# A change to a kernel

A Trainium2 kernel in Tile for eight cores. Each change is traced through the code before it is run; then its result is given, and at the end why.

## The inputs

From the reference program:

~~~python
kernel_name = 'mk_adaln_d1_jaxref_r8_e7a46e'
~~~

The reference program's inputs, by name, type and shape, before any split over the cores:

~~~text
L0_attn_x: bfloat16 [4, 512, 256]
L0_attn_wq: bfloat16 [2048, 256]
L0_attn_wk: bfloat16 [2048, 256]
L0_attn_wv: bfloat16 [2048, 256]
L0_attn_wo: bfloat16 [256, 2048]
L0_attn_q_norm_w: bfloat16 [128]
L0_attn_k_norm_w: bfloat16 [128]
L0_attn_rope_cos: bfloat16 [256, 64]
L0_attn_rope_sin: bfloat16 [256, 64]
L0_ffn_gate_weight: bfloat16 [64, 256]
L0_ffn_Wg: bfloat16 [64, 176, 256]
L0_ffn_Wu: bfloat16 [64, 176, 256]
L0_ffn_Wd: bfloat16 [64, 256, 176]
L0_ffn_Sg: bfloat16 [352, 256]
L0_ffn_Su: bfloat16 [352, 256]
L0_ffn_Sd: bfloat16 [256, 352]
L0_c: bfloat16 [4, 256]
L0_wmod: bfloat16 [256, 1536]
~~~

## The kernel

This version passes the check below. Parts that the changes do not touch are left out, as marked.

~~~python
from contextlib import ExitStack
import numpy as np
import concourse.bass as bass
from concourse import mybir
from concourse.replica_groups import get_cc_xor_peer_info
BF = mybir.dt.bfloat16
F = mybir.dt.float32
H = mybir.dt.float16
R = mybir.dt.float32r
U32 = mybir.dt.uint32
I32 = mybir.dt.int32
ALU = mybir.AluOpType
AF = mybir.ActivationFunctionType
AX = mybir.AxisListType
PSUM = bass.MemoryType.PSUM
DRAM = bass.MemoryType.DRAM
GROUPS = [list(range(8))]
C3 = ("core_a", "core_b", "hbm")
C2 = ("core_a", "core_b")
def input_shard_spec():
    return {
        "L0_attn_x": (C2, None, None),
        "L0_attn_wq": ("hbm", None),
        "L0_attn_wk": ("hbm", None),
        "L0_attn_wv": ("hbm", None),
        "L0_attn_wo": (None, "hbm"),
        "L0_ffn_Wg": (C3, None, None),
        "L0_ffn_Wu": (C3, None, None),
        "L0_ffn_Wd": (C3, None, None),
        "L0_c": (C2, None),
    }
def _tables():
    q = np.arange(768)
    c, e = q % 96, q // 96
    je = np.arange(128)
    ee, jj = je % 8, je // 8
    t = {}
    match = ee[:, None] == e[None, :]
    t["crow"] = np.where(match, c[None, :], -1)
    t["match8"] = (ee[:, None] == np.arange(8)[None, :]) * 1.0
    t["c95"] = np.where(t["match8"] > 0, 95.0, -1.0)
    t["lexcl"] = ((ee[:, None] == ee[None, :]) & (jj[:, None] < jj[None, :])) * 1.0
    selo = np.zeros((128, 6, 128))
    for x in q[c == 95]:
        m, p = divmod(x, 128)
        selo[p, m, ee == e[x]] = 1
    t["selo"] = selo
    t["mask16"] = (jj[:, None] == np.arange(16)[None, :]) * 1.0
    f = {}
    f["is95"] = (c.reshape(6, 128).T == 95) * 4096.0
    f["mb"] = (je[:, None] >= 80) * 1.0
    f["ms"] = (je[:, None] >= 32) * 1.0
    eq = e.reshape(6, 128).T
    et = np.zeros((128, 6, 120))
    for m in range(6):
        et[np.arange(128), m, 56 + eq[:, m]] = 1
    rows = np.concatenate([np.arange(2048), c])[None]
# ... lines 58 to 63 left out
def kernel(tc, ins, outs):
    nc = tc.nc
    V, A, G, T, S = nc.vector, nc.scalar, nc.gpsimd, nc.tensor, nc.sync
    I = {k.replace("L0_attn_", "").replace("L0_ffn_", "").replace("L0_", ""): v[:] for k, v in ins.items()}
# ... lines 68 to 78 left out
    with ExitStack() as top:
        P = top.enter_context(tc.sbuf_pool(name="P", bufs=1))
        DR = top.enter_context(tc.tile_pool(name="DR", bufs=1, space=DRAM))
        def sb(shape, dt, name):
            return P.tile(shape, dt, name=name)
        PX = top.enter_context(tc.sbuf_pool(name="PX", bufs=2))
        att = ExitStack()
        W = att.enter_context(tc.sbuf_pool(name="W", bufs=1))
        x_sb = W.tile([128, 4, 256], BF, name="x_sb")
        x_r = x_d.rearrange("(j p) d -> p j d", p=128)
        S.dma_start(out=x_sb[:], in_=x_r)
# ... lines 90 to 93 left out
        def load_T(w):
            wT[w] = W.tile([128, 2, 1024], BF, name=w + "T")
            S.dma_start_transpose(wT[w][:], I[w])
# ... lines 97 to 99 left out
        S.dma_start(out=wmod[:, :, 0:512], in_=wm_d[:, :, 0:512])
        load_T("wq")
        cs = sb([8, 2, 64], BF, "cs")
        S.dma_start(out=cs[:, 0, :], in_=I["rope_cos"][bass.ds(half * 8, 8), :])
        S.dma_start(out=cs[:, 1, :], in_=I["rope_sin"][bass.ds(half * 8, 8), :])
        qk = sb([8, 2, 128], BF, "qk")
        S.dma_start(out=qk[:, 0, :], in_=I["q_norm_w"].unsqueeze(0).broadcast_to([8, 128]))
        S.dma_start(out=qk[:, 1, :], in_=I["k_norm_w"].unsqueeze(0).broadcast_to([8, 128]))
        load_T("wv")
        woT = W.tile([128, 8, 256], BF, name="woT")
        S.dma_start_transpose(woT[:], I["wo"])
        S.dma_start(out=wmod[:, :, 512:1536], in_=wm_d[:, :, 512:1536])
        x_own = sb([128, 2, 256], BF, "x_own")
        S.dma_start(out=x_own[:], in_=x_d[bass.ds(half * 256, 256), :].rearrange("(j p) d -> p j d", p=128))
        gaten = sb([64, 256], BF, "gaten")
        S.dma_start(out=gaten[:], in_=I["gate_weight"])
# ... lines 116 to 129 left out
        S.dma_start(out=hc[:], in_=hcat[:])
        hv, o = {}, 0
# ... lines 132 to 135 left out
        S.dma_start(out=fc[:], in_=fcat[:])
        fv, o = {}, 0
# ... lines 138 to 141 left out
        S.dma_start(out=rowc[:], in_=rows_d[:].broadcast_to([128, 2816]))
        iot, cthr = rowc[:, 0:2048], rowc[:, 2048:2816]
        esel = sb([128, 6, 64], H, "esel")
        S.dma_start(out=esel[:], in_=etc_d[:, :, bass.ds(56 - pid * 8, 64)])
        idf = sb([128, 128], F, "idf")
# ... lines 147 to 150 left out
        idh = sb([128, 128], H, "idh")
# ... lines 152 to 158 left out
        jnk = sb([128, 1], F, "jnk")
        onesm = sb([128, 128], H, "onesm")
        G.memset(onesm[:], 1.0)
        c128 = sb([128, 2], H, "c128")
        G.memset(c128[:], 128.0)
        mean_ = sb([128, 128], F, "mean_")
        G.memset(mean_[:], 1.0 / 256)
        selk = sb([32, 16], R, "selk")
        V.tensor_tensor(selk[:], idf[0:32, 0:16], idf[0:32, 16:32], op=ALU.add)
        ones2 = sb([128, 2], H, "ones2")
        V.tensor_copy(ones2[:], onesm[:, 0:2])
        cT = sb([128, 2], F, "cT")
        scf = sb([128, 2], F, "scf")
        sc = sb([128, 2], H, "sc")
        modc = sb([128, 12], F, "modc")
# ... lines 174 to 176 left out
        ga = sb([128, 256], F, "ga")
        sbr, cbr = sb([128, 256], H, "sbr"), sb([128, 256], H, "cbr")
        gTc = sb([128, 2, 64], F, "gTc")
        crow64 = sb([128, 64], F, "crow64")
        gcol = sb([128, 8], F, "gcol")
        part = sb([128, 4, 256], H, "part")
        def gsign(E, out, in_, tmp):
            E.tensor_scalar(tmp, in_, 0.0, 2.0, op0=ALU.is_ge, op1=ALU.mult)
            E.tensor_scalar(tmp, tmp, 1.0, None, op0=ALU.subtract)
            E.tensor_tensor(out, in_, tmp, op=ALU.mult)
            E.tensor_scalar(out, out, 0.25, None, op0=ALU.max)
            E.tensor_tensor(out, out, tmp, op=ALU.mult)
        with att as st:
            W2 = st.enter_context(tc.sbuf_pool(name="W2", bufs=2))
            pA = st.enter_context(tc.tile_pool(name="pA", bufs=1, space=PSUM))
            pB = st.enter_context(tc.tile_pool(name="pB", bufs=2, space=PSUM))
            pC = st.enter_context(tc.tile_pool(name="pC", bufs=3, space=PSUM))
            pD = st.enter_context(tc.tile_pool(name="pD", bufs=2, space=PSUM))
            ET = mybir.EngineType
            st.enter_context(tc.manual_schedule(engines={ET.PE, ET.Activation, ET.DVE, ET.Pool}))
            st1 = W.tile([128, 4, 6], F, name="st1")
            mv1 = W.tile([128, 4, 2], F, name="mv1")
            rs1 = W.tile([128, 4], F, name="rs1")
            xn = W.tile([128, 4, 256], F, name="xn")
            wR = {w: W.tile([128, 2, 1024], R, name=w + "R") for w in ("wk", "wq")}
            hT = W.tile([128, 2, 512], R, name="hT")
            hT16 = W.tile([128, 2, 512], H, name="hT16")
            wjunk = W.tile([128, 512], BF, name="wjunk")
# ... lines 205 to 219 left out
            pj = pB.tile([128, 512], F, name="pj", tag="b")
            for _ in range(11):
                T.matmul(pj[:], lhsT=wjunk[:, 0:128], rhs=wjunk[:], start=True, stop=True)
            pts = [pC.tile([128, 512], F, name="pt", tag="c") for _ in range(2)]
            for j in range(4):
# ... lines 225 to 227 left out
                if j == 1:
                    pm = pD.tile([128, 4], F, name="pm", tag="a")
# ... lines 230 to 237 left out
            vt = W.tile([128, 4, 8, 130], H, name="vt")
            V.memset(vt[:, :, :, 128:130], 1.0)
            oT = W.tile([128, 8, 512], H, name="oT")
            epsb = W.tile([128, 1], F, name="epsb")
            V.memset(epsb[:], 1e-6)
            def proj(p, w, h):
                for k in range(2):
                    T.matmul(p, lhsT=wR[w][:, k, h * 128 : h * 128 + 128], rhs=hT[:, k, :], start=k == 0, stop=k == 1)
            def kproj(h):
                pk[h] = pC.tile([128, 512], F, name="pk", tag="c")
                proj(pk[h][:], "wk", h)
                sqk[h] = W2.tile([128, 512], H, name="sqk", tag="sqk", bufs=3)
                A.activation(sqk[h][:], pk[h][:], AF.Square)
            def knorm(h):
                ssb[h] = pD.tile([128, 512], F, name="ssb", tag="a")
                T.matmul(ssb[h][:], lhsT=onesm[:], rhs=sqk[h][:], start=True, stop=True)
                rb = W2.tile([128, 512], F, name="rb", tag="rb", bufs=3)
                A.activation(rb[:], ssb[h][:], AF.Abs_reciprocal_sqrt, bias=epsb[:], scale=1.0 / 128)
                kT[h] = W2.tile([128, 512], R, name="kT", tag="kT", bufs=8)
                V.scalar_tensor_tensor(kT[h][:], pk[h][:], gcol[:, h : h + 1], rb[:], op0=ALU.mult, op1=ALU.mult)
            def qproj(h, ev):
                pq = pB.tile([128, 512], F, name="pq", tag="b")
                proj(pq[:], "wq", h)
                qT[h] = W2.tile([128, 512], R, name="qT", tag="qT", bufs=4)
                (A.copy if ev is A else V.tensor_copy)(qT[h][:], pq[:])
                sqq[h] = PX.tile([128, 512], H, name="sqq", tag="sqq")
                G.tensor_tensor(sqq[h][:], qT[h][:].bitcast(F), qT[h][:].bitcast(F), op=ALU.mult)
            def qnorm(h):
                pss = pA.tile([128, 4], F, name="pss", tag="s")
                for i in range(4):
                    T.matmul(pss[:, i : i + 1], lhsT=sqq[h][:, i * 128 : i * 128 + 128], rhs=onesm[:, 0:1], start=True, stop=True)
                rq[h] = W.tile([128, 4], F, name=f"rq{h}")
                V.tensor_scalar(rq[h][:], pss[:], 1.0 / 128, 1e-6, op0=ALU.mult, op1=ALU.add)
                G.tensor_tensor(rq[h][:], rq[h][:], mh[:, 0:4], op=ALU.pow)
            def gcols():
                csq = W.tile([8, 2, 64], F, name="csq")
                V.tensor_tensor(csq[:], cs[:], cs[:], op=ALU.mult)
                cs2 = W.tile([8, 64], F, name="cs2")
                V.tensor_tensor(cs2[:], csq[:, 0, :], csq[:, 1, :], op=ALU.add)
                qkw = W.tile([8, 128], F, name="qkw")
# ... lines 278 to 282 left out
                pg = pD.tile([128, 8], F, name="pg", tag="a")
                T.transpose(pg[:], qkw[:], idf[0:8, 0:8])
                V.tensor_copy(gcol[:], pg[:])
            def vproj(j, n, ev):
                pp = pB.tile([128, 512], F, name="pp", tag="b")
                for k in range(2):
                    T.matmul(pp[:], lhsT=hT16[:, k, j * 128 : j * 128 + 128], rhs=wT["wv"][:, k, n * 512 : n * 512 + 512], start=k == 0, stop=k == 1)
                (A.copy if ev is A else V.tensor_copy)(vt[:, j, n * 4 : n * 4 + 4, 0:128], pp[:].rearrange("p (h d) -> p h d", d=128))
            pws = []
            def wo_(hs, ts=range(4)):
                for i in ts:
                    for h in hs:
                        T.matmul(pws[i][:], lhsT=oT[:, h, i * 128 : i * 128 + 128], rhs=woT[:, h, :], start=h == 0, stop=h == 7)
            blk = lambda i: i * (i + 1) // 2 * 128
            att_ = {}
            def scores(h):
                tnh = W2.tile([128, 1280], F, name="tnh", tag="tnh", bufs=3)
                att_[h] = {"tnh": tnh}
                p3 = pC.tile([128, 512], F, name="psc", tag="c")
                p2 = pC.tile([128, 512], F, name="psc", tag="c")
                p1 = pC.tile([128, 512], F, name="psc", tag="c")
                att_[h]["psc"] = ((3, p3[:]), (2, p2[:, 0:384]), (1, p1[:, 0:256]), (0, p2[:, 384:512]))
                for i, dst in att_[h]["psc"]:
                    n = (i + 1) * 128
                    T.matmul(dst, lhsT=qT[h][:, i * 128 : i * 128 + 128], rhs=kT[h][:, 0:n], start=True, stop=True)
            def tanhs(h):
                tnh = att_[h]["tnh"]
                for i, dst in att_[h]["psc"]:
                    n = (i + 1) * 128
                    A.activation(tnh[:, blk(i) : blk(i) + n], dst, AF.Tanh, scale=rq[h][:, i : i + 1])
            def masks(h):
                tnh = att_[h]["tnh"]
                B = lambda i, j: tnh[:, blk(i) + j * 128 : blk(i) + j * 128 + 128]
                for i in (3, 2, 1, 0):
                    dg = B(i, i)
                    G.affine_select(dg, dg, pattern=[[-1, 128]], compare_op=ALU.is_ge, fill=-1e4, base=0, channel_multiplier=1)
            def maxes(h):
                mx = W2.tile([128, 4], F, name="mx", tag="mx")
                nmx = W2.tile([128, 4], F, name="nmx", tag="nmx")
                att_[h]["nmx"] = nmx
                for i in (3, 2, 1, 0):
                    V.tensor_reduce(mx[:, i : i + 1], att_[h]["tnh"][:, blk(i) : blk(i + 1)], axis=AX.X, op=ALU.max)
                V.tensor_scalar(nmx[:], mx[:], -50.0, None, op0=ALU.mult)
            def exps(h):
                pr_ = W2.tile([128, 1280], H, name="pr_", tag="pr_")
                att_[h]["pr"] = pr_
                for i in (3, 2, 1, 0):
                    n = (i + 1) * 128
                    A.activation(pr_[:, blk(i) : blk(i) + n], att_[h]["tnh"][:, blk(i) : blk(i) + n], AF.Exp, scale=50.0, bias=att_[h]["nmx"][:, i : i + 1])
            SP_ = ((1, (3, 10)), (0, (0, 3)))
            def ptrans(h):
                pT = W2.tile([128, 1280], H, name="pT", tag="pT")
                att_[h]["pT"] = pT
                for u, (a, b) in SP_:
                    ptp = pD.tile([128, 1024], H, name="ptp", tag="a")
                    for n in range(a, b):
                        T.transpose(ptp[:, (n - a) * 128 : (n - a) * 128 + 128], att_[h]["pr"][:, n * 128 : n * 128 + 128], idh[:])
                    (A.copy if h == 7 and u == 0 else V.tensor_copy)(pT[:, a * 128 : b * 128], ptp[:, 0 : (b - a) * 128])
            def av(h, mm=True, ev=True):
                if mm:
                    av_mm(h)
                if ev:
                    av_ev(h)
            def av_mm(h):
                att_[h]["po"] = {}
                pT = att_[h]["pT"]
                for u, _ in SP_:
                    po = pB.tile([128, 2, 130], F, name="po", tag="b")
                    att_[h]["po"][u] = po
                    for i in (2 * u, 2 * u + 1):
                        for j in range(i + 1):
                            T.matmul(po[:, i % 2, :], lhsT=pT[:, blk(i) + j * 128 : blk(i) + j * 128 + 128], rhs=vt[:, j, h, :], start=j == 0, stop=j == i)
            def av_ev(h):
                on = W2.tile([128, 4, 128], H, name="on", tag="on")
                rinv = W2.tile([128, 4], F, name="rinv", tag="rinv")
                att_[h]["on"] = on
                for u, _ in SP_:
                    po = att_[h]["po"][u]
                    V.reciprocal(rinv[:, 2 * u : 2 * u + 2], po[:, :, 128])
                    V.tensor_tensor(on[:, 2 * u : 2 * u + 2, :], po[:, :, 0:128], rinv[:, 2 * u : 2 * u + 2].unsqueeze(2).broadcast_to([128, 2, 128]), op=ALU.mult)
            def otrans(h, ev):
                pot = pD.tile([128, 512], H, name="pot", tag="a")
                for i in range(4):
                    T.transpose(pot[:, i * 128 : i * 128 + 128], att_[h]["on"][:, i, :], idh[:])
                (A.copy if ev is A else V.tensor_copy)(oT[:, h, :], pot[:])
            scb = W.tile([128, 2, 128], H, name="scb")
            gatef = W.tile([64, 256], F, name="gatef")
            gTr = W.tile([128, 2, 64], F, name="gTr")
            gTs = W.tile([128, 2, 64], F, name="gTs")
            def mods_cols():
                pm2 = pB.tile([128, 8], F, name="pm2", tag="b")
                for i in range(4, 12):
                    for k in range(2):
                        T.matmul(pm2[:, i - 4 : i - 3], lhsT=wmod[:, k, i * 128 : i * 128 + 128], rhs=sc[:, k : k + 1], start=k == 0, stop=k == 1)
                V.tensor_copy(modc[:, 4:12], pm2[:])
            def mods_row(i, dst):
                pmr = pB.tile([128, 256], F, name="pmr", tag="b")
                for k in range(2):
                    T.matmul(pmr[:], lhsT=scb[:, k, :], rhs=wmod[:, k, i * 256 : i * 256 + 256], start=k == 0, stop=k == 1)
                V.tensor_scalar(dst[:], pmr[:], 1.0 if i == 4 else 0.0, None, op0=ALU.add)
            def gates():
                pgt = pB.tile([128, 2, 64], F, name="pgt", tag="b")
                for k in range(2):
                    T.transpose(pgt[:, k, :], gatef[:, k * 128 : k * 128 + 128], idf[0:64, 0:64])
                V.tensor_copy(gTr[:], pgt[:])
            def signs():
                G.tensor_scalar(modc[:, 8:10], modc[:, 8:10], 1.0, None, op0=ALU.add)
                for k in range(2):
                    G.tensor_scalar(gTs[:, k, :], gTr[:, k, :], modc[:, 8 + k : 9 + k], None, op0=ALU.mult)
                gsign(G, gac[:], modc[:, 4:6], gtc[:])
                gsign(G, gbc[:], modc[:, 10:12], gtc[:])
            def gates2():
                pga = pB.tile([128, 256], F, name="pga", tag="b")
                for k in range(2):
                    T.matmul(pga[:, k * 128 : k * 128 + 128], lhsT=gac[:, k : k + 1].broadcast_to([128, 128]), rhs=idf[:], start=True, stop=True)
                V.tensor_copy(ga[:], pga[:])
                pmn = pB.tile([128, 2, 64], F, name="pmn", tag="b")
                for k in range(2):
                    T.matmul(pmn[:, 0, :], lhsT=mean_[:], rhs=gTs[:, k, :], start=k == 0, stop=k == 1)
                for k in range(2):
                    T.matmul(pmn[:, 1, :], lhsT=modc[:, 6 + k : 7 + k].broadcast_to([128, 128]), rhs=gTr[:, k, :], start=k == 0, stop=k == 1)
                V.tensor_tensor(gTc[:], gTs[:], pmn[:, 0:1, :].broadcast_to([128, 2, 64]), op=ALU.subtract)
                V.tensor_copy(crow64[:], pmn[:, 1, :])
            for k in range(2):
                G.tensor_copy(hT16[:, k, :], hT[:, k, :].bitcast(F))
            G.tensor_copy(scb[:], sc[:].unsqueeze(2).broadcast_to([128, 2, 128]))
            gcols()
            kproj(0)
# ... lines 411 to 435 left out
            def open_wo():
                pws.extend(p_.tile([128, 256], F, name="pw_", tag=t_) for p_, t_ in ((pC, "c"), (pC, "c"), (pC, "c"), (pA, "s")))
# ... lines 438 to 468 left out
            open_wo()
            wo_(range(5))
            exps(6)
            maxes(7)
            av_ev(5)
            otrans(5, V)
            ptrans(6)
            gates2()
            av(6)
            exps(7)
            wo_([5])
            otrans(6, V)
            ptrans(7)
            wo_([6])
            pos = []
            on = W2.tile([128, 4, 128], H, name="on", tag="on")
            rinv = W2.tile([128, 4], F, name="rinv", tag="rinv")
            pT = att_[7]["pT"]
            for u in (1, 0):
                po = pB.tile([128, 2, 130], F, name="po", tag="b")
                pos.append(po)
                for i in (2 * u, 2 * u + 1):
                    for j in range(i + 1):
                        T.matmul(po[:, i % 2, :], lhsT=pT[:, blk(i) + j * 128 : blk(i) + j * 128 + 128], rhs=vt[:, j, 7, :], start=j == 0, stop=j == i)
                V.reciprocal(rinv[:, 2 * u : 2 * u + 2], po[:, :, 128])
                V.tensor_scalar(on[:, 2 * u, :], po[:, 0, 0:128], rinv[:, 2 * u : 2 * u + 1], None, op0=ALU.mult)
                A.activation(on[:, 2 * u + 1, :], po[:, 1, 0:128], AF.Copy, scale=rinv[:, 2 * u + 1 : 2 * u + 2])
            A.activation(jnk[:], eps5[:], AF.Abs_reciprocal_sqrt)
            for u in (1, 0):
                pot = pD.tile([128, 256], H, name="pot", tag="a")
                for i in range(2):
                    T.transpose(pot[:, i * 128 : i * 128 + 128], on[:, 2 * u + i, :], idh[:])
                V.tensor_copy(oT[:, 7, u * 256 : u * 256 + 256], pot[:])
                for i in (2 * u, 2 * u + 1):
                    wo_([7], (i,))
                for i in (2 * u, 2 * u + 1):
                    V.tensor_tensor(part[:, i, :], pws[i][:], ga[:], op=ALU.mult)
        recv = PX.tile([128, 512], H, name="recv", tag="sqq")[:].rearrange("p (j d) -> p j d", j=2)
        with tc.collective(replica_groups=GROUPS, shared_outs=[recv], sems=1, stream="pair") as cc:
            for arm in tc.SwitchCoreId(engines=[mybir.EngineType.Pool], n=128):
                r = arm.logical % 8
                peer = get_cc_xor_peer_info(arm.logical, 1)
# ... lines 511 to 517 left out
        Z = top.enter_context(tc.sbuf_pool(name="Z", bufs=1))
        x1T = Z.tile([128, 2, 256], F, name="x1T")
        h2w = Z.tile([128, 2, 320], H, name="h2w")
        wenc = Z.tile([128, 8, 2, 8], F, name="wenc")
        w8 = Z.tile([128, 16, 8], F, name="w8")
        hbuf = DR.tile([2048, 320], H, name="hbuf")
        h2T = Z.tile([128, 2, 256], H, name="h2T")
        sact = Z.tile([128, 3, 256], H, name="sact")
        with ExitStack() as st:
            X = st.enter_context(tc.sbuf_pool(name="X", bufs=1))
            pA = st.enter_context(tc.tile_pool(name="qA", bufs=3, space=PSUM))
            pB = st.enter_context(tc.tile_pool(name="qB", bufs=3, space=PSUM))
            ET = mybir.EngineType
            with tc.manual_schedule(engines={ET.PE, ET.Activation, ET.DVE}):
                xp = X.tile([128, 2, 256], F, name="xp")
                V.tensor_tensor(xp[:], x_own[:], part[:, bass.ds(vhalf * 2, 2), :], op=ALU.add)
                px = [pA.tile([128, 256], F, name="px", tag="a") for _ in range(2)]
                for k in range(2):
# ... lines 536 to 544 left out
                x1 = X.tile([128, 2, 256], F, name="x1")
                st2 = X.tile([128, 2, 6], F, name="st2")
                mv2 = X.tile([128, 2, 2], F, name="mv2")
# ... lines 548 to 553 left out
                rs2 = X.tile([128, 2], F, name="rs2")
                A.activation(rs2[:], mv2[:, :, 1], AF.Abs_reciprocal_sqrt, bias=eps5[:])
                A.activation(jnk[:], eps5[:], AF.Exp)
                plg = pB.tile([128, 2, 64], F, name="plg", tag="b")
# ... lines 558 to 560 left out
                lg = X.tile([128, 2, 64], F, name="lg")
                for j in range(2):
                    V.scalar_tensor_tensor(lg[:, j, :], plg[:, j, :], rs2[:, j : j + 1], crow64[:], op0=ALU.mult, op1=ALU.add)
                gm = X.tile([128, 2, 8], F, name="gm")
                t8 = X.tile([128, 2, 8], F, name="t8")
                u8 = X.tile([128, 2, 8], F, name="u8")
                nmx = X.tile([128, 2], F, name="nmx2")
                sel = X.tile([128, 2, 64], F, name="sel")
                ex = X.tile([128, 2, 64], F, name="ex")
                sm = X.tile([128, 2], F, name="sm")
                nb = X.tile([128, 2], F, name="nb")
                xn2 = X.tile([128, 2, 256], H, name="xn2")
                lm = X.tile([128, 2, 64], F, name="lm")
# ... lines 574 to 601 left out
            with tc.collective(replica_groups=GROUPS, shared_outs=[w8[:], hbuf[:]], sems=2) as cc:
# ... lines 603 to 607 left out
                )
                cc.wait_inc(cc.sems[0], 16, acquire=[w8[:]])
                cc.wait_inc(cc.sems[1], 16, acquire=[hbuf[:]])
            ph = pB.tile([128, 2, 256], H, name="ph", tag="b")
            for k in range(2):
# ... lines 613 to 615 left out
            for m, o_ in ((0, 0), (1, 128), (2, 224)):
                pgu = pB.tile([128, 2, 256], F, name="pgu", tag="b")
# ... lines 618 to 620 left out
                sl = X.tile([128, 256], H, name="sl", tag="sl", bufs=2)
                A.activation(sl[:], pgu[:, 0, :], AF.Silu)
                if m == 2:
                    V.scalar_tensor_tensor(sact[:, m, :], sl[:], fv["ms"], pgu[:, 1, :], op0=ALU.mult, op1=ALU.mult)
                else:
                    V.tensor_tensor(sact[:, m, :], sl[:], pgu[:, 1, :], op=ALU.mult)
        ysb = [Z.tile([128, 8, 256], H, name=f"ysb{k}") for k in range(2)]
        with ExitStack() as st:
            Y = st.enter_context(tc.sbuf_pool(name="Y", bufs=1))
            pA = st.enter_context(tc.tile_pool(name="rA", bufs=4, space=PSUM))
            pB = st.enter_context(tc.tile_pool(name="rB", bufs=4, space=PSUM))
            pw8 = pA.tile([128, 128], F, name="pw8", tag="a")
            T.transpose(pw8[:], w8[:].rearrange("p j e -> p (j e)"), idf[:])
            mT = Y.tile([128, 128], H, name="mT")
            V.tensor_scalar(mT[:], pw8[:], 0.0, None, op0=ALU.is_gt)
            cum = Y.tile([128, 128], H, name="cum")
            V.tensor_tensor_scan(cum[:], onesm[:], mT[:], 0.0, ALU.mult, ALU.add)
            tot = cum[:, 127:128]
            pof = pA.tile([128, 12], F, name="pof", tag="a")
            T.matmul(pof[:, 0:1], lhsT=hv["lexcl"], rhs=tot, start=True, stop=True)
            T.matmul(pof[:, 2:10], lhsT=tot.broadcast_to([128, 128]), rhs=hv["match8"], start=True, stop=True)
            of = Y.tile([128, 10], F, name="of")
            V.tensor_copy(of[:, 0:1], pof[:, 0:1])
            V.tensor_copy(of[:, 2:10], pof[:, 2:10])
            oin = Y.tile([128, 1], F, name="oin")
            V.tensor_tensor(oin[:], of[:, 0:1], tot, op=ALU.add)
            t95 = Y.tile([128, 8], F, name="t95")
            V.tensor_tensor(t95[:], hv["match8"], of[:, 2:10], op=ALU.mult)
            V.scalar_tensor_tensor(hv["crow"].rearrange("p (e c) -> p e c", c=96)[:, :, 95], t95[:], -1.0, hv["c95"], op0=ALU.add, op1=ALU.max)
            V.tensor_scalar(cthr.rearrange("p (e c) -> p e c", c=96)[:, :, 95], of[:, 2:10], 1.0, 95.0, op0=ALU.subtract, op1=ALU.max)
            gpos = Y.tile([128, 128], H, name="gpos")
            gneg = Y.tile([128, 128], H, name="gneg")
            V.tensor_scalar(gpos[:], cum[:], of[:, 0:1], None, op0=ALU.add)
            V.tensor_scalar(gneg[:], gpos[:], -1.0, None, op0=ALU.mult)
            aex = Y.tile([128, 768], H, name="aex")
            ain = Y.tile([128, 768], H, name="ain")
            V.tensor_scalar(aex[:], hv["crow"], of[:, 0:1], None, op0=ALU.is_ge)
            V.tensor_scalar(ain[:], hv["crow"], oin[:, 0:1], None, op0=ALU.is_ge)
            le = Y.tile([128, 768], H, name="le")
            ptk = pA.tile([128, 6], F, name="ptk", tag="a")
            for u in range(2):
                us = slice(u * 384, u * 384 + 384)
                pM = pB.tile([128, 384], F, name="pM", tag="b")
                T.matmul(pM[:], lhsT=gpos[:], rhs=aex[:, us], start=True, stop=False)
                T.matmul(pM[:], lhsT=gneg[:], rhs=ain[:, us], start=False, stop=True)
                V.tensor_tensor(le[:, us], pM[:], cthr[:, us], op=ALU.is_le)
                for m in range(3 * u, 3 * u + 3):
                    T.matmul(ptk[:, m : m + 1], lhsT=ain[:, m * 128 : m * 128 + 128], rhs=c128[:, 0:1], start=True, stop=False)
                    T.matmul(ptk[:, m : m + 1], lhsT=le[:, m * 128 : m * 128 + 128], rhs=onesm[:, 0:1], start=False, stop=True)
            idx = Y.tile([128, 6], U32, name="idx")
            V.tensor_scalar(idx[:], ptk[:], 2047.0, None, op0=ALU.min)
            tokc = Y.tile([128, 6], F, name="tokc")
            V.tensor_tensor(tokc[:], ptk[:], fv["is95"], op=ALU.add)
            rows = Y.tile([128, 6, 320], H, name="rows")
            for m in range(6):
                G.indirect_dma_start(rows[:, m, :], None, hbuf[:], bass.IndirectOffsetOnAxis(ap=idx[:, m : m + 1], axis=0))
            comb = Y.tile([128, 6, 2048], H, name="comb")
            for m in range(6):
                V.tensor_scalar(comb[:, m, :], iot, tokc[:, m : m + 1], None, op0=ALU.is_equal)
            wov = Y.tile([128, 128], H, name="wov")
            V.tensor_scalar(wov[:], pw8[:], 1.0, None, op0=ALU.subtract)
            ovm = Y.tile([128, 128], H, name="ovm")
            V.tensor_scalar(ovm[:], gpos[:], 96.0, None, op0=ALU.is_ge)
            V.tensor_tensor(ovm[:], ovm[:], mT[:], op=ALU.mult)
            V.tensor_tensor(wov[:], wov[:], ovm[:], op=ALU.mult)
            wox = Y.tile([128, 16, 128], H, name="wox")
            V.tensor_tensor(wox[:], wov[:].unsqueeze(1).broadcast_to([128, 16, 128]), hv["mask16"].unsqueeze(2).broadcast_to([128, 16, 128]), op=ALU.mult)
            bufT = Y.tile([128, 2, 768], H, name="bufT")
            wsl = Y.tile([128, 6, 64], F, name="wsl")
            wq_ = Y.tile([128, 6], F, name="wq_")
            ap = [Y.tile([128, 2, 3, 2, 128], H, name=f"ap{g}") for g in range(2)]
            for g in range(2):
                G.memset(ap[g][:], 0.0)
            osb = Y.tile([128, 6, 256], H, name="osb")
            for g in range(2):
                for k in range(2):
                    p_ = pA.tile([128, 384], H, name="pbt", tag="a")
                    for mm in range(3):
                        T.transpose(p_[:, mm * 128 : mm * 128 + 128], rows[:, g * 3 + mm, k * 128 : k * 128 + 128], idh[:])
                    (A.copy if k else V.tensor_copy)(bufT[:, k, g * 384 : g * 384 + 384], p_[:])
                ms = slice(3 * g, 3 * g + 3)
                V.tensor_tensor(wsl[:, ms, :], rows[:, ms, 256:320], esel[:, ms, :], op=ALU.mult)
                V.tensor_reduce(wq_[:, ms], wsl[:, ms, :], axis=AX.X, op=ALU.add)
                V.scalar_tensor_tensor(wq_[:, ms], fv["is95"][:, ms], 1.0 / 4096, wq_[:, ms], op0=ALU.mult, op1=ALU.max)
                for kc in range(2):
                    pz = []
                    for wt in (wgT, wuT):
                        p0 = pB.tile([128, 384], F, name="p0", tag="b")
# ... lines 709 to 716 left out
                    sl = Y.tile([128, 384], H, name="sl2", tag="sl2", bufs=2)
# ... lines 718 to 728 left out
                for mm in range(3):
                    po = pA.tile([128, 256], F, name="pout", tag="a")
                    for n, (kc, q) in enumerate(((0, 0), (0, 1), (1, 0), (1, 1))):
                        T.matmul(po[:], lhsT=ap[g][:, kc, mm, q, :], rhs=wdT[:, kc, (g * 4 + mm + q) * 256 : (g * 4 + mm + q) * 256 + 256], start=n == 0, stop=n == 3)
                    m = g * 3 + mm
                    A.activation(osb[:, m, :], po[:], AF.Copy, scale=wq_[:, m : m + 1])
            po95 = pA.tile([128, 256], F, name="po95", tag="a")
            for m in range(6):
                T.matmul(po95[:], lhsT=hv["selo"][:, m * 128 : m * 128 + 128], rhs=osb[:, m, :], start=m == 0, stop=m == 5)
            r95 = Y.tile([128, 256], H, name="r95")
            V.tensor_copy(r95[:], po95[:])
            woxf = wox[:].rearrange("p j t -> p (j t)")
            for k in range(2):
                for n in range(4):
                    py = pB.tile([128, 512], F, name="py", tag="b")
                    for m in range(6):
                        T.matmul(py[:], lhsT=osb[:, m, k * 128 : k * 128 + 128], rhs=comb[:, m, n * 512 : n * 512 + 512], start=m == 0, stop=False)
                    T.matmul(py[:], lhsT=r95[:, k * 128 : k * 128 + 128], rhs=woxf[:, n * 512 : n * 512 + 512], start=False, stop=True)
                    (A.copy if n % 2 else V.tensor_copy)(ysb[k][:, 2 * n : 2 * n + 2, :].rearrange("p s t -> p (s t)"), py[:])
        yr = [Z.tile([128, 8, 256], H, name=f"yr{k}") for k in range(2)]
        finT = Z.tile([128, 2, 256], BF, name="finT")
        fin = Z.tile([128, 2, 2, 128], BF, name="fin")
        fall = [Z.tile([128, 8, 256], BF, name=f"fall{j}") for j in range(2)]
        with tc.tile_pool(name="sA", bufs=2, space=PSUM) as pA:
# ... lines 753 to 757 left out
            pfT = pA.tile([128, 2, 2, 128], BF, name="pfT", tag="t")
            for k in range(2):
                pf = pA.tile([128, 256], F, name="pf", tag="f")
# ... lines 761 to 778 left out
~~~

## The check

Each version is built for the chip and then run in the instruction-level simulator with its race detector on. The run must end, and the outputs must be finite and agree with the reference within bounds. A version can fail by a data race, a semaphore race, a deadlock, NaN or inf, wrong values, a read of memory that it has not written, or a refusal by the build. The simulator fills memory that was never written with NaN and refuses most reads of bytes that still belong to an earlier tile. Tile gives a tile its slot at its first write; tiles of one tag take their slots in the order in which the code first writes them, while other ready work may be reordered; a deadlock over slots is found when the kernel is built. The race detector takes semaphore waits and drains, with what follows from them, as order. Queue order serves between TensorE's matmuls and transposes, except in the row-tile case below; on another engine it does not order a compute instruction's write after an earlier compute instruction's read, whatever the distance. It also counts as data races, when nothing orders them, two engines on one PSUM bank and 32-partition quadrant, reads included; two matmuls from different row tiles of one tiling mode into one bank and quadrant; and two Pool instructions in which different Q7 cores both read or both write the same 16 partitions, the cores being counted from each operand's start partition. A wait on an engine's compute instruction covers its earlier compute instructions. Most reads of SBUF or PSUM bytes last written under another tensor's name are refused, padding included.

## Change 1, to the kernel above

~~~diff
--- before.py
+++ after.py
@@ -33,19 +33,13 @@
     q = np.arange(768)
     c, e = q % 96, q // 96
     je = np.arange(128)
-    ee, jj = je % 8, je // 8
+    ee, jj = je // 16, je % 16
     t = {}
     match = ee[:, None] == e[None, :]
     t["crow"] = np.where(match, c[None, :], -1)
     t["match8"] = (ee[:, None] == np.arange(8)[None, :]) * 1.0
     t["c95"] = np.where(t["match8"] > 0, 95.0, -1.0)
     t["lexcl"] = ((ee[:, None] == ee[None, :]) & (jj[:, None] < jj[None, :])) * 1.0
-    selo = np.zeros((128, 6, 128))
-    for x in q[c == 95]:
-        m, p = divmod(x, 128)
-        selo[p, m, ee == e[x]] = 1
-    t["selo"] = selo
-    t["mask16"] = (jj[:, None] == np.arange(16)[None, :]) * 1.0
     f = {}
     f["is95"] = (c.reshape(6, 128).T == 95) * 4096.0
     f["mb"] = (je[:, None] >= 80) * 1.0
@@ -160,7 +154,7 @@
         onesm = sb([128, 128], H, "onesm")
         G.memset(onesm[:], 1.0)
         c128 = sb([128, 2], H, "c128")
-        G.memset(c128[:], 128.0)
+        G.memset(c128[:], -128.0)
         mean_ = sb([128, 128], F, "mean_")
         G.memset(mean_[:], 1.0 / 256)
         selk = sb([32, 16], R, "selk")
@@ -330,19 +324,20 @@
                     n = (i + 1) * 128
                     A.activation(pr_[:, blk(i) : blk(i) + n], att_[h]["tnh"][:, blk(i) : blk(i) + n], AF.Exp, scale=50.0, bias=att_[h]["nmx"][:, i : i + 1])
             SP_ = ((1, (3, 10)), (0, (0, 3)))
-            def ptrans(h):
-                pT = W2.tile([128, 1280], H, name="pT", tag="pT")
-                att_[h]["pT"] = pT
+            def ptrans(h, us=(1, 0)):
+                if us[0] == 1:
+                    att_[h]["pT"] = W2.tile([128, 1280], H, name="pT", tag="pT")
+                pT = att_[h]["pT"]
                 for u, (a, b) in SP_:
+                    if u not in us:
+                        continue
                     ptp = pD.tile([128, 1024], H, name="ptp", tag="a")
                     for n in range(a, b):
                         T.transpose(ptp[:, (n - a) * 128 : (n - a) * 128 + 128], att_[h]["pr"][:, n * 128 : n * 128 + 128], idh[:])
                     (A.copy if h == 7 and u == 0 else V.tensor_copy)(pT[:, a * 128 : b * 128], ptp[:, 0 : (b - a) * 128])
-            def av(h, mm=True, ev=True):
-                if mm:
-                    av_mm(h)
-                if ev:
-                    av_ev(h)
+            def av(h):
+                av_mm(h)
+                av_ev(h)
             def av_mm(h):
                 att_[h]["po"] = {}
                 pT = att_[h]["pT"]
@@ -352,14 +347,18 @@
                     for i in (2 * u, 2 * u + 1):
                         for j in range(i + 1):
                             T.matmul(po[:, i % 2, :], lhsT=pT[:, blk(i) + j * 128 : blk(i) + j * 128 + 128], rhs=vt[:, j, h, :], start=j == 0, stop=j == i)
-            def av_ev(h):
+            def av_ev(h, split=False):
                 on = W2.tile([128, 4, 128], H, name="on", tag="on")
                 rinv = W2.tile([128, 4], F, name="rinv", tag="rinv")
                 att_[h]["on"] = on
                 for u, _ in SP_:
                     po = att_[h]["po"][u]
                     V.reciprocal(rinv[:, 2 * u : 2 * u + 2], po[:, :, 128])
-                    V.tensor_tensor(on[:, 2 * u : 2 * u + 2, :], po[:, :, 0:128], rinv[:, 2 * u : 2 * u + 2].unsqueeze(2).broadcast_to([128, 2, 128]), op=ALU.mult)
+                    if split:
+                        V.tensor_scalar(on[:, 2 * u, :], po[:, 0, 0:128], rinv[:, 2 * u : 2 * u + 1], None, op0=ALU.mult)
+                        A.activation(on[:, 2 * u + 1, :], po[:, 1, 0:128], AF.Copy, scale=rinv[:, 2 * u + 1 : 2 * u + 2])
+                    else:
+                        V.tensor_tensor(on[:, 2 * u : 2 * u + 2, :], po[:, :, 0:128], rinv[:, 2 * u : 2 * u + 2].unsqueeze(2).broadcast_to([128, 2, 128]), op=ALU.mult)
             def otrans(h, ev):
                 pot = pD.tile([128, 512], H, name="pot", tag="a")
                 for i in range(4):
@@ -391,18 +390,18 @@
                     G.tensor_scalar(gTs[:, k, :], gTr[:, k, :], modc[:, 8 + k : 9 + k], None, op0=ALU.mult)
                 gsign(G, gac[:], modc[:, 4:6], gtc[:])
                 gsign(G, gbc[:], modc[:, 10:12], gtc[:])
+            pg2 = []
             def gates2():
-                pga = pB.tile([128, 256], F, name="pga", tag="b")
+                pga = pB.tile([128, 384], F, name="pga", tag="b")
+                pg2.append(pga)
                 for k in range(2):
                     T.matmul(pga[:, k * 128 : k * 128 + 128], lhsT=gac[:, k : k + 1].broadcast_to([128, 128]), rhs=idf[:], start=True, stop=True)
-                V.tensor_copy(ga[:], pga[:])
-                pmn = pB.tile([128, 2, 64], F, name="pmn", tag="b")
-                for k in range(2):
-                    T.matmul(pmn[:, 0, :], lhsT=mean_[:], rhs=gTs[:, k, :], start=k == 0, stop=k == 1)
-                for k in range(2):
-                    T.matmul(pmn[:, 1, :], lhsT=modc[:, 6 + k : 7 + k].broadcast_to([128, 128]), rhs=gTr[:, k, :], start=k == 0, stop=k == 1)
-                V.tensor_tensor(gTc[:], gTs[:], pmn[:, 0:1, :].broadcast_to([128, 2, 64]), op=ALU.subtract)
-                V.tensor_copy(crow64[:], pmn[:, 1, :])
+                A.copy(ga[:], pga[:, 0:256])
+                for k in range(2):
+                    T.matmul(pga[:, 256:320], lhsT=mean_[:], rhs=gTs[:, k, :], start=k == 0, stop=k == 1)
+                for k in range(2):
+                    T.matmul(pga[:, 320:384], lhsT=modc[:, 6 + k : 7 + k].broadcast_to([128, 128]), rhs=gTr[:, k, :], start=k == 0, stop=k == 1)
+                A.copy(crow64[:], pga[:, 320:384])
             for k in range(2):
                 G.tensor_copy(hT16[:, k, :], hT[:, k, :].bitcast(F))
             G.tensor_copy(scb[:], sc[:].unsqueeze(2).broadcast_to([128, 2, 128]))
@@ -473,36 +472,28 @@
             av_ev(5)
             otrans(5, V)
             ptrans(6)
+            exps(7)
+            ptrans(7, (1,))
+            av_mm(6)
+            ptrans(7, (0,))
+            wo_([5])
+            av_ev(6, True)
+            av_mm(7)
+            otrans(6, A)
             gates2()
-            av(6)
-            exps(7)
-            wo_([5])
-            otrans(6, V)
-            ptrans(7)
+            av_ev(7, True)
             wo_([6])
-            pos = []
-            on = W2.tile([128, 4, 128], H, name="on", tag="on")
-            rinv = W2.tile([128, 4], F, name="rinv", tag="rinv")
-            pT = att_[7]["pT"]
-            for u in (1, 0):
-                po = pB.tile([128, 2, 130], F, name="po", tag="b")
-                pos.append(po)
-                for i in (2 * u, 2 * u + 1):
-                    for j in range(i + 1):
-                        T.matmul(po[:, i % 2, :], lhsT=pT[:, blk(i) + j * 128 : blk(i) + j * 128 + 128], rhs=vt[:, j, 7, :], start=j == 0, stop=j == i)
-                V.reciprocal(rinv[:, 2 * u : 2 * u + 2], po[:, :, 128])
-                V.tensor_scalar(on[:, 2 * u, :], po[:, 0, 0:128], rinv[:, 2 * u : 2 * u + 1], None, op0=ALU.mult)
-                A.activation(on[:, 2 * u + 1, :], po[:, 1, 0:128], AF.Copy, scale=rinv[:, 2 * u + 1 : 2 * u + 2])
             A.activation(jnk[:], eps5[:], AF.Abs_reciprocal_sqrt)
             for u in (1, 0):
                 pot = pD.tile([128, 256], H, name="pot", tag="a")
                 for i in range(2):
-                    T.transpose(pot[:, i * 128 : i * 128 + 128], on[:, 2 * u + i, :], idh[:])
+                    T.transpose(pot[:, i * 128 : i * 128 + 128], att_[7]["on"][:, 2 * u + i, :], idh[:])
                 V.tensor_copy(oT[:, 7, u * 256 : u * 256 + 256], pot[:])
                 for i in (2 * u, 2 * u + 1):
                     wo_([7], (i,))
                 for i in (2 * u, 2 * u + 1):
                     V.tensor_tensor(part[:, i, :], pws[i][:], ga[:], op=ALU.mult)
+            V.tensor_tensor(gTc[:], gTs[:], pg2[0][:, 256:320].unsqueeze(1).broadcast_to([128, 2, 64]), op=ALU.subtract)
         recv = PX.tile([128, 512], H, name="recv", tag="sqq")[:].rearrange("p (j d) -> p j d", j=2)
         with tc.collective(replica_groups=GROUPS, shared_outs=[recv], sems=1, stream="pair") as cc:
             for arm in tc.SwitchCoreId(engines=[mybir.EngineType.Pool], n=128):
@@ -523,6 +514,9 @@
         hbuf = DR.tile([2048, 320], H, name="hbuf")
         h2T = Z.tile([128, 2, 256], H, name="h2T")
         sact = Z.tile([128, 3, 256], H, name="sact")
+        ap = [Z.tile([128, 2, 3, 2, 128], H, name=f"ap{g}") for g in range(2)]
+        for g in range(2):
+            G.memset(ap[g][:], 0.0)
         with ExitStack() as st:
             X = st.enter_context(tc.sbuf_pool(name="X", bufs=1))
             pA = st.enter_context(tc.tile_pool(name="qA", bufs=3, space=PSUM))
@@ -629,68 +623,68 @@
             Y = st.enter_context(tc.sbuf_pool(name="Y", bufs=1))
             pA = st.enter_context(tc.tile_pool(name="rA", bufs=4, space=PSUM))
             pB = st.enter_context(tc.tile_pool(name="rB", bufs=4, space=PSUM))
-            pw8 = pA.tile([128, 128], F, name="pw8", tag="a")
-            T.transpose(pw8[:], w8[:].rearrange("p j e -> p (j e)"), idf[:])
-            mT = Y.tile([128, 128], H, name="mT")
-            V.tensor_scalar(mT[:], pw8[:], 0.0, None, op0=ALU.is_gt)
-            cum = Y.tile([128, 128], H, name="cum")
-            V.tensor_tensor_scan(cum[:], onesm[:], mT[:], 0.0, ALU.mult, ALU.add)
-            tot = cum[:, 127:128]
-            pof = pA.tile([128, 12], F, name="pof", tag="a")
-            T.matmul(pof[:, 0:1], lhsT=hv["lexcl"], rhs=tot, start=True, stop=True)
-            T.matmul(pof[:, 2:10], lhsT=tot.broadcast_to([128, 128]), rhs=hv["match8"], start=True, stop=True)
-            of = Y.tile([128, 10], F, name="of")
-            V.tensor_copy(of[:, 0:1], pof[:, 0:1])
-            V.tensor_copy(of[:, 2:10], pof[:, 2:10])
-            oin = Y.tile([128, 1], F, name="oin")
-            V.tensor_tensor(oin[:], of[:, 0:1], tot, op=ALU.add)
-            t95 = Y.tile([128, 8], F, name="t95")
-            V.tensor_tensor(t95[:], hv["match8"], of[:, 2:10], op=ALU.mult)
-            V.scalar_tensor_tensor(hv["crow"].rearrange("p (e c) -> p e c", c=96)[:, :, 95], t95[:], -1.0, hv["c95"], op0=ALU.add, op1=ALU.max)
-            V.tensor_scalar(cthr.rearrange("p (e c) -> p e c", c=96)[:, :, 95], of[:, 2:10], 1.0, 95.0, op0=ALU.subtract, op1=ALU.max)
-            gpos = Y.tile([128, 128], H, name="gpos")
-            gneg = Y.tile([128, 128], H, name="gneg")
-            V.tensor_scalar(gpos[:], cum[:], of[:, 0:1], None, op0=ALU.add)
-            V.tensor_scalar(gneg[:], gpos[:], -1.0, None, op0=ALU.mult)
-            aex = Y.tile([128, 768], H, name="aex")
-            ain = Y.tile([128, 768], H, name="ain")
-            V.tensor_scalar(aex[:], hv["crow"], of[:, 0:1], None, op0=ALU.is_ge)
-            V.tensor_scalar(ain[:], hv["crow"], oin[:, 0:1], None, op0=ALU.is_ge)
-            le = Y.tile([128, 768], H, name="le")
-            ptk = pA.tile([128, 6], F, name="ptk", tag="a")
-            for u in range(2):
-                us = slice(u * 384, u * 384 + 384)
-                pM = pB.tile([128, 384], F, name="pM", tag="b")
-                T.matmul(pM[:], lhsT=gpos[:], rhs=aex[:, us], start=True, stop=False)
-                T.matmul(pM[:], lhsT=gneg[:], rhs=ain[:, us], start=False, stop=True)
-                V.tensor_tensor(le[:, us], pM[:], cthr[:, us], op=ALU.is_le)
-                for m in range(3 * u, 3 * u + 3):
-                    T.matmul(ptk[:, m : m + 1], lhsT=ain[:, m * 128 : m * 128 + 128], rhs=c128[:, 0:1], start=True, stop=False)
-                    T.matmul(ptk[:, m : m + 1], lhsT=le[:, m * 128 : m * 128 + 128], rhs=onesm[:, 0:1], start=False, stop=True)
-            idx = Y.tile([128, 6], U32, name="idx")
-            V.tensor_scalar(idx[:], ptk[:], 2047.0, None, op0=ALU.min)
-            tokc = Y.tile([128, 6], F, name="tokc")
-            V.tensor_tensor(tokc[:], ptk[:], fv["is95"], op=ALU.add)
             rows = Y.tile([128, 6, 320], H, name="rows")
-            for m in range(6):
-                G.indirect_dma_start(rows[:, m, :], None, hbuf[:], bass.IndirectOffsetOnAxis(ap=idx[:, m : m + 1], axis=0))
             comb = Y.tile([128, 6, 2048], H, name="comb")
-            for m in range(6):
-                V.tensor_scalar(comb[:, m, :], iot, tokc[:, m : m + 1], None, op0=ALU.is_equal)
-            wov = Y.tile([128, 128], H, name="wov")
-            V.tensor_scalar(wov[:], pw8[:], 1.0, None, op0=ALU.subtract)
-            ovm = Y.tile([128, 128], H, name="ovm")
-            V.tensor_scalar(ovm[:], gpos[:], 96.0, None, op0=ALU.is_ge)
-            V.tensor_tensor(ovm[:], ovm[:], mT[:], op=ALU.mult)
-            V.tensor_tensor(wov[:], wov[:], ovm[:], op=ALU.mult)
-            wox = Y.tile([128, 16, 128], H, name="wox")
-            V.tensor_tensor(wox[:], wov[:].unsqueeze(1).broadcast_to([128, 16, 128]), hv["mask16"].unsqueeze(2).broadcast_to([128, 16, 128]), op=ALU.mult)
+            with tc.manual_schedule(engines={ET.PE, ET.DVE, ET.Pool}):
+                pw8 = pA.tile([128, 128], F, name="pw8", tag="a")
+                T.transpose(pw8[:], w8[:].rearrange("p j e -> p e j"), idf[:])
+                mT = Y.tile([128, 128], H, name="mT")
+                V.tensor_scalar(mT[:], pw8[:], 0.0, None, op0=ALU.is_gt)
+                cum = Y.tile([128, 128], H, name="cum")
+                V.tensor_tensor_scan(cum[:], onesm[:], mT[:], 0.0, ALU.mult, ALU.add)
+                tot = cum[:, 127:128]
+                pof = pA.tile([128, 12], F, name="pof", tag="a")
+                T.matmul(pof[:, 0:1], lhsT=hv["lexcl"], rhs=tot, start=True, stop=True)
+                T.matmul(pof[:, 2:10], lhsT=tot.broadcast_to([128, 128]), rhs=hv["match8"], start=True, stop=True)
+                oin = Y.tile([128, 1], F, name="oin")
+                V.tensor_tensor(oin[:], pof[:, 0:1], tot, op=ALU.add)
+                gpos = Y.tile([128, 128], H, name="gpos")
+                V.tensor_scalar(gpos[:], cum[:], pof[:, 0:1], None, op0=ALU.add)
+                t95 = Y.tile([128, 8], F, name="t95")
+                V.tensor_tensor(t95[:], hv["match8"], pof[:, 2:10], op=ALU.mult)
+                V.tensor_scalar(cthr.rearrange("p (e c) -> p e c", c=96)[:, :, 95], pof[:, 2:10], 1.0, 95.0, op0=ALU.subtract, op1=ALU.max)
+                V.scalar_tensor_tensor(hv["crow"].rearrange("p (e c) -> p e c", c=96)[:, :, 95], t95[:], -1.0, hv["c95"], op0=ALU.add, op1=ALU.max)
+                aex = Y.tile([128, 768], H, name="aex")
+                ain = Y.tile([128, 768], H, name="ain")
+                le = Y.tile([128, 768], H, name="le")
+                ptk = [pA.tile([128, 3], F, name="ptk", tag="a") for _ in range(2)]
+                idx = Y.tile([128, 6], U32, name="idx")
+                tokc = Y.tile([128, 6], F, name="tokc")
+                pM = []
+                for u in range(2):
+                    us = slice(u * 384, u * 384 + 384)
+                    V.tensor_scalar(aex[:, us], hv["crow"][:, us], pof[:, 0:1], None, op0=ALU.is_ge)
+                    V.tensor_scalar(ain[:, us], hv["crow"][:, us], oin[:, 0:1], -1.0, op0=ALU.is_ge, op1=ALU.mult)
+                    pM.append(pB.tile([128, 384], F, name="pM", tag="b"))
+                    T.matmul(pM[u][:], lhsT=gpos[:], rhs=aex[:, us], start=True, stop=False)
+                    T.matmul(pM[u][:], lhsT=gpos[:], rhs=ain[:, us], start=False, stop=True)
+                for u in range(2):
+                    us = slice(u * 384, u * 384 + 384)
+                    V.tensor_tensor(le[:, us], pM[u][:], cthr[:, us], op=ALU.is_le)
+                    for mm in range(3):
+                        ms = slice((3 * u + mm) * 128, (3 * u + mm) * 128 + 128)
+                        T.matmul(ptk[u][:, mm : mm + 1], lhsT=ain[:, ms], rhs=c128[:, 0:1], start=True, stop=False)
+                        T.matmul(ptk[u][:, mm : mm + 1], lhsT=le[:, ms], rhs=onesm[:, 0:1], start=False, stop=True)
+                for u in range(2):
+                    V.tensor_scalar(idx[:, 3 * u : 3 * u + 3], ptk[u][:], 2047.0, None, op0=ALU.min)
+                for m in range(6):
+                    G.indirect_dma_start(rows[:, m, :], None, hbuf[:], bass.IndirectOffsetOnAxis(ap=idx[:, m : m + 1], axis=0))
+                for u in range(2):
+                    V.tensor_tensor(tokc[:, 3 * u : 3 * u + 3], ptk[u][:], fv["is95"][:, 3 * u : 3 * u + 3], op=ALU.add)
+                wov = Y.tile([128, 128], H, name="wov")
+                V.tensor_scalar(wov[:], pw8[:], 1.0, None, op0=ALU.subtract)
+                ovm = Y.tile([128, 128], H, name="ovm")
+                V.tensor_scalar(ovm[:], gpos[:], 96.0, None, op0=ALU.is_ge)
+                V.tensor_tensor(ovm[:], ovm[:], mT[:], op=ALU.mult)
+                V.tensor_tensor(wov[:], wov[:], ovm[:], op=ALU.mult)
+                for m in range(6):
+                    V.tensor_scalar(comb[:, m, :], iot, tokc[:, m : m + 1], None, op0=ALU.is_equal)
+            for e in range(8):
+                m, p = divmod(96 * e + 95, 128)
+                S.dma_start(out=comb[p : p + 1, m, :].rearrange("p (j t) -> p j t", t=128), in_=wov[e * 16 : e * 16 + 16, :])
             bufT = Y.tile([128, 2, 768], H, name="bufT")
             wsl = Y.tile([128, 6, 64], F, name="wsl")
             wq_ = Y.tile([128, 6], F, name="wq_")
-            ap = [Y.tile([128, 2, 3, 2, 128], H, name=f"ap{g}") for g in range(2)]
-            for g in range(2):
-                G.memset(ap[g][:], 0.0)
             osb = Y.tile([128, 6, 256], H, name="osb")
             for g in range(2):
                 for k in range(2):
@@ -732,18 +726,11 @@
                         T.matmul(po[:], lhsT=ap[g][:, kc, mm, q, :], rhs=wdT[:, kc, (g * 4 + mm + q) * 256 : (g * 4 + mm + q) * 256 + 256], start=n == 0, stop=n == 3)
                     m = g * 3 + mm
                     A.activation(osb[:, m, :], po[:], AF.Copy, scale=wq_[:, m : m + 1])
-            po95 = pA.tile([128, 256], F, name="po95", tag="a")
-            for m in range(6):
-                T.matmul(po95[:], lhsT=hv["selo"][:, m * 128 : m * 128 + 128], rhs=osb[:, m, :], start=m == 0, stop=m == 5)
-            r95 = Y.tile([128, 256], H, name="r95")
-            V.tensor_copy(r95[:], po95[:])
-            woxf = wox[:].rearrange("p j t -> p (j t)")
             for k in range(2):
                 for n in range(4):
                     py = pB.tile([128, 512], F, name="py", tag="b")
                     for m in range(6):
-                        T.matmul(py[:], lhsT=osb[:, m, k * 128 : k * 128 + 128], rhs=comb[:, m, n * 512 : n * 512 + 512], start=m == 0, stop=False)
-                    T.matmul(py[:], lhsT=r95[:, k * 128 : k * 128 + 128], rhs=woxf[:, n * 512 : n * 512 + 512], start=False, stop=True)
+                        T.matmul(py[:], lhsT=osb[:, m, k * 128 : k * 128 + 128], rhs=comb[:, m, n * 512 : n * 512 + 512], start=m == 0, stop=m == 5)
                     (A.copy if n % 2 else V.tensor_copy)(ysb[k][:, 2 * n : 2 * n + 2, :].rearrange("p s t -> p (s t)"), py[:])
         yr = [Z.tile([128, 8, 256], H, name=f"yr{k}") for k in range(2)]
         finT = Z.tile([128, 2, 256], BF, name="finT")
~~~

### Trace

1. The diff, hunk by hunk.
 - `_tables`: `ee, jj` become `je // 16, je % 16`; `selo` and `mask16` go.
 - `c128` becomes -128.
 - `ptrans` takes `us`, so its two `ptp` tiles (pD, tag "a", bufs=2) can be issued apart.
 - `av_ev` gains `split`: the second row block of each `po` is scaled by `A.activation`.
 - `gates2`: one `pga` [128,384] F (pB, tag "b", bufs=2) replaces `pga` and `pmn`; its evacuations are `A.copy`; the `gTc` subtraction moves to the end of the attention block.
 - The attention tail is reordered: `ptrans(7)` in two parts, `av_mm(6)`, `av_ev(6, True)`, `av_mm(7)`, `otrans(6, A)`, `gates2()`, `av_ev(7, True)`, `wo_([6])`.
 - `ap` and its Pool memsets move from Y to Z.
 - Routing: (e j) row order, manual order on PE, DVE and Pool, `ptk` as two tiles, `ain` negated, `gneg` removed.
 - Eight SP DMAs put `wov` into `comb`; the `r95` matmuls are removed.

2. Table order against the transpose. `w8` is [128,16,8]; "p j e -> p e j" makes output row 16e+j, and `ee = je // 16`, `jj = je % 16` describe that row. `mb` and `ms` use `je` only. The parts of `_tables` left out cannot be checked; `hv` names still used are crow, match8, c95 and lexcl, all still made.

3. Do the signs agree? `ain` is now -1 where the row passes and 0 elsewhere. `pM` = gpos·aex + gpos·ain, equal to the old aex term plus `gneg`·ain. `ptk` = ain·(-128) + le·1, so +128 per passed row as before. That agrees.

4. Slots in rA: `pw8`, `pof`, `ptk[0]`, `ptk[1]` fill four, and `pM` takes two of rB's four. Each padded tile is one bank, so 4 + 4 = 8. The last DVE read of `pw8` is `wov`, before any `pbt` is needed; no wait there points backwards.

5. New PSUM operands. `oin`, `t95` and the `cthr` update each have one PSUM tensor input; `gpos` and `aex` use `pof[:, 0:1]` as a pointer scalar. The Trainium skill's PSUM page allows a VectorE instruction one PSUM tensor input and says pointer scalars do not count. Legal.

6. The `comb` patch. Row 96e+95: e=0 gives (m,p)=(0,95); e=1 (1,63); e=4 (3,95); e=7 (5,127). Source rows 16e..16e+15 by 128 columns land at j*128+t, the token index of `iot`. `tokc` has 4096 added on those rows, so the compare wrote zeros, and `S.dma_start` rewrites them; Tile orders it after the DVE write and before the `py` matmuls. The old product selo·osb·wov·mask16 gives the same sum.

7. `ap` in Z: 2·3·2·128·2 = 3072 bytes each, 6 KiB held longer, with `wox` (4 KiB) and others gone from Y. The total cannot be formed. The memsets write both `ap` tiles under their own names before the later writes and reads.

8. W2 rings in the tail. `pT` has bufs=2: `pT` of head 7 takes head 5's slot, whose reader `av_mm(5)` precedes `av_ev(5)` in effect. `on` has two slots: `on` of head 7 needs `otrans(5, V)` done, which is earlier. `pr_` of head 7 needs `ptrans(5)` done, which must precede `av_ev(5)`. No problem there.

9. pD ring: pot5, ptp6 u1, ptp6 u0, ptp7 u1, ptp7 u0, pot6, then two `pot`. Each is emptied by one copy, written straight after its transposes. The copy of ptp7 u0 is on Activation, followed there by the head-6 activations. Does any of those wait on a later pD tile? ptp7 u0 is written on PE before `wo_([5])` and `av_mm(7)`, and needs only ptp6 u0's copy on DVE. It closes.

10. pB ring, two slots x and y. `po` of head 6: u=1 in x, u=0 in y, once `av_ev(5)` has read head 5's. `av_ev(6, True)` reads both: DVE reciprocal and tensor_scalar, Activation activation. `av_mm(7)` then puts po7 u=1 in x and po7 u=0 in y. The Activation instructions for head 6 stand after the ptp7 u0 copy, whose transposes precede `av_mm(7)` on PE, so that reuse closes.

11. Next user of "b": `gates2()` is called before `av_ev(7, True)`. Its `pga = pB.tile([128, 384], F, name="pga", tag="b")` is the third tile after po7 u=1 and po7 u=0, with bufs=2. First writes of a tag follow code order, so `pga` needs a head-7 `po` slot back. The readers of po7 are all in `av_ev(7, True)`: for u=1 the DVE reciprocal and `V.tensor_scalar(on[:, 2, :], ...)`, and `A.activation(on[:, 3, :], po[:, 1, 0:128], AF.Copy, ...)`; for u=0 the same with rows 0 and 1. Each slot's release therefore needs an Activation instruction.

12. Does Activation reach that instruction? The block runs under `tc.manual_schedule(engines={ET.PE, ET.Activation, ET.DVE, ET.Pool})`, so Activation keeps the written order: otrans6 copy, `A.copy(ga[:], pga[:, 0:256])`, `A.copy(crow64[:], pga[:, 320:384])`, then the two activations of `av_ev(7, True)`. `A.copy(ga...)` waits for the PE matmuls into `pga`. Those wait for a "b" slot. Either slot is freed only after an activation standing behind `A.copy(ga...)`. The cycle: A.copy(ga) → PE pga matmul → release of po7 → A.activation on po7 → A.copy(ga).

13. Could a way round exist? DVE is not blocked: its `gates2` copies were removed, so reciprocal and tensor_scalar of u=1 run, yet the release depends on all accessors, the Activation read included. `pB` at this call is still the two-slot pool; the name is rebound to qB only later. `pga` holds its slot on until the final `gTc` subtraction, which cannot help. In the version before, `gates2()` came ahead of `av(6)`, with `po` of head 5 already read, so no such ring existed.

14. Weighing: steps 2 to 10 close as far as the printed lines reach; the unfamiliar shapes (three-dimensional transpose input, [1,16,128] from [16,128]) remain small doubts with no line against them. The cycle of steps 11 and 12 is fixed by written order and slot count and independent of timing, so it would be met first. The forecast is that the build finds a deadlock over the pB slots.

Verdict before the run: it deadlocks (chance of passing: 5 in 100).

### Result

The version was refused by the build.

~~~text
AssertionError: matmul: the stationary operand (lhsT) lowers to [[128, 128], [1, 8], [8, 16]], which must be a [K, M] pattern with exactly one free dimension (got 3 dims including the partition dim); slice or rearrange lhsT so its free dims merge (the compiler back end: "RHS AP can only have one free dimension")
~~~

## Trying a fix

The message gives the stationary operand as [[128, 128], [1, 8], [8, 16]]. It comes from T.transpose(pw8[:], w8[:].rearrange("p j e -> p e j"), idf[:]). w8 is [128, 16, 8], so e steps 1 with count 8 and j steps 8 with count 16; in (e j) order they cannot merge, whereas the old (j e) did. Rows 16e+j are needed by the new tables, so the data must be laid out densely first; a DVE copy into an [128, 8, 16] tile does that exactly. Steps 11 and 12 also name a real cycle, which this earlier refusal hid: pga needs a po7 slot, whose Activation reader stands behind A.copy(ga). gates2() goes after av_ev(7, True); before av_mm(7), pga would hold a slot that po7 needs until the last gTc read.

~~~diff
--- before.py
+++ after.py
@@ -481,6 +481,6 @@
             av_mm(7)
             otrans(6, A)
+            av_ev(7, True)
             gates2()
-            av_ev(7, True)
             wo_([6])
             A.activation(jnk[:], eps5[:], AF.Abs_reciprocal_sqrt)
@@ -628,5 +628,7 @@
             with tc.manual_schedule(engines={ET.PE, ET.DVE, ET.Pool}):
                 pw8 = pA.tile([128, 128], F, name="pw8", tag="a")
-                T.transpose(pw8[:], w8[:].rearrange("p j e -> p e j"), idf[:])
+                w8e = Y.tile([128, 8, 16], F, name="w8e")
+                V.tensor_copy(w8e[:], w8[:].rearrange("p j e -> p e j"))
+                T.transpose(pw8[:], w8e[:].rearrange("p e j -> p (e j)"), idf[:])
                 mT = Y.tile([128, 128], H, name="mT")
                 V.tensor_scalar(mT[:], pw8[:], 0.0, None, op0=ALU.is_gt)
~~~

The dense tile gives the transpose one free dimension of 128, and pga now reuses a po7 slot whose readers all stand earlier on both engines. The copy adds 512 bytes per partition to Y, which lost the 4 KiB wox. The remaining doubt is the eight comb DMAs, whose [1, 16, 128] destination meets a [16, 128] source; that form may be refused. Left-out lines and the total space weigh less. Chance of passing: 66 in 100.

The patched version passed the check.

The pass confirms that the dense `w8e` operand is accepted and that the eight `comb` DMAs build as written. It cures the refusal for the check; the patched version was not run on a chip. Moving `gates2()` was not tested alone, so the cycle stays a reading of the code. The move gives up writing the gate matmuls ahead of `av_ev(7, True)`. Keeping the old row order would also avoid this operand shape, but the tables and DMA sources would have to match it.

## Why change 1 failed

The transpose passes its data as the stationary operand of a matmul, and the builder allows that operand one free dimension besides the partitions; the rule comes from the message itself. Before the change `"p j e -> p (j e)"` kept the tile's own order, so each row was read as one dense run.

On a chip. The build refuses this version, so no program exists and nothing reaches a chip.

The trace in hindsight. Step 2 worked out row 16e+j rightly but did not write the operand's steps and counts. Step 14 left the "three-dimensional transpose input" as a small doubt, though the old line had `(j e)` and the new one no longer describes one run.

Steps 11 to 13 hold as a reading of slot count and written order. The build stopped earlier, at the matmul call, so the cycle was not run, and the patched version moves `gates2()` out of it. Step 14's claim that the cycle would be met first was false, and the verdict of a deadlock named the wrong refusal.

To carry over. When a change permutes or slices the axes of a TensorE transpose's data, or of a matmul's stationary operand outside the DoubleRow modes, write its [step, count] list and check that the free dimensions merge into one, since the builder refuses more than one.
